# A change to a kernel

A Trainium2 kernel in Tile for eight cores. Each change is traced through the code before it is run; then its result is given, and at the end why.

## The inputs

From the reference program:

~~~python
kernel_name = 'mk_adj_preln_d2_adj_512_28f7ba'
~~~

The reference program's inputs, by name, type and shape, before any split over the cores:

~~~text
x: bfloat16 [128, 128, 512]
adj: bfloat16 [128, 128]
L0_gnn_b: bfloat16 [128]
L1_gnn_Wq: bfloat16 [512, 512]
L1_gnn_bq: bfloat16 [512]
L1_gnn_Wk: bfloat16 [512, 512]
L1_gnn_bk: bfloat16 [512]
L1_gnn_Wv: bfloat16 [512, 512]
L1_gnn_bv: bfloat16 [512]
~~~

## The kernel

This version passes the check below.

~~~python
from concourse import bass, mybir
from concourse.libnrt import get_dma_mask_from_physical, logical_to_physical_core_id
from concourse.masks import make_identity
BF = mybir.dt.bfloat16
F32 = mybir.dt.float32
I32 = mybir.dt.int32
ACT = mybir.ActivationFunctionType
ALU = mybir.AluOpType
AX = mybir.AxisListType
ENG = mybir.EngineType
NCORES = 8
NB = 16
NBATCH = 128
N = 128
D = 512
H = 8
GROUPS = [1, 1, 2, 2, 2, 2, 2, 1, 1, 1, 1]
CHUNKS = (
    [(b, 2, 0, D) for b in range(0, 6, 2)]
    + [(b, 1, 0, D) for b in range(6, 10)]
    + [(b, 1, c, D // 2) for b in range(10, NB) for c in (0, D // 2)]
)
NCH = len(CHUNKS)
TAIL = 13
RUNS = [(b, ch) for b, ch, c0, _ in CHUNKS if c0 == 0]
SAFE_LO, SAFE_HI = 1e-28, 1e28
EPS = 1e-5
def input_shard_spec():
    return {}
def kernel(tc, ins, outs):
    nc = tc.nc
    x, adj = ins["x"], ins["adj"]
    out = outs[0]
    pid = nc.sync.partition_id()
    const_cm = tc.sbuf_pool(name="const", bufs=1)
    const = const_cm.__enter__()
    adj_sb = const.tile([N, N], BF, name="adj_sb")
    wq = const.tile([128, 4, D], BF, name="wq")
    wk = const.tile([128, 4, D], BF, name="wk")
    wv = const.tile([128, 4, D], BF, name="wv")
    rows = const.tile([16, 128], BF, name="rows")
    bvb = const.tile([128, D], BF, name="bvb")
    ident = const.tile([128, 128], BF, name="ident")
    eps = const.tile([128, 1], F32, name="eps")
    adjT = const.tile([128, 128], BF, name="adjT")
    adjT0 = const.tile([128, 128], BF, name="adjT0")
    diag = const.tile([128, 128], BF, name="diag")
    maskT = const.tile([128, 128], BF, name="maskT")
    bias = const.tile([128, 16], F32, name="bias")
    warm = const.tile([128, 512], BF, name="warm")
    recs = const.tile([128, NB, H], F32, name="recs")
    ok = const.tile([128, NB * H], F32, name="ok")
    okc = const.tile([128, 1], F32, name="okc")
    flags = const.tile([128, NCORES], F32, name="flags")
    bq3 = bias[:, 0:4].rearrange("p (m o) -> p m o", o=1)
    bk3 = bias[:, 4:8].rearrange("p (m o) -> p m o", o=1)
    maskT3 = maskT[:].rearrange("p (o i) -> p o i", o=1).broadcast_to([128, 4, 128])
    bvb3 = bvb[:].rearrange("p (h d) -> p h d", h=H)
    with (
        tc.sbuf_pool(name="big", bufs=1) as big,
        tc.sbuf_pool(name="work", bufs=3) as work,
        tc.sbuf_pool(name="grp", bufs=2) as grp,
        tc.psum_pool(name="pmm", bufs=8) as pmm,
    ):
        xall = big.tile([N, NB, D], BF, name="xall")
        recv = [big.tile([N, NCORES - 1, ch, w], BF, name=f"recv{c}") for c, (_, ch, _, w) in enumerate(CHUNKS)]
        def load_x(b, ch):
            nc.sync.dma_start(
                out=xall[:, b : b + ch, :],
                in_=x[bass.ds(pid * ch + b * NCORES, ch), :, :].rearrange("b n d -> n b d"),
            )
        nc.scalar.preload_act_table_set("natural_log_exp_and_others")
        nc.vector.memset(warm[:], 0.0)
        nc.vector.memset(eps[:], EPS)
        nc.vector.memset(rows[:], 0.0)
        nc.vector.memset(flags[:], 1.0)
        def load_x1(b):
            row = x[bass.ds(pid * RUNS[0][1] + b, 1), :, :]
            nc.sync.dma_start(out=xall[:, b, :], in_=row.rearrange("o n d -> (o n) d"))
        wq_in = ins["L1_gnn_Wq"][:, :].rearrange("(k p) n -> p k n", p=128)
        nc.scalar.dma_start(out=wq[:, 0:2, :], in_=wq_in[:, 0:2, :])
        load_x1(0)
        nc.scalar.dma_start(out=adj_sb[:], in_=adj[:, :])
        nc.scalar.dma_start(out=rows[0:4, :], in_=ins["L1_gnn_bq"][:].rearrange("(m p) -> m p", p=128))
        nc.scalar.dma_start(out=rows[4:8, :], in_=ins["L1_gnn_bk"][:].rearrange("(m p) -> m p", p=128))
        nc.scalar.dma_start(out=rows[8:9, :], in_=ins["L0_gnn_b"][:].rearrange("(m p) -> m p", p=128))
        nc.sync.dma_start(out=wq[:, 2:4, :], in_=wq_in[:, 2:4, :])
        load_x1(1)
        nc.sync.dma_start(out=wk[:], in_=ins["L1_gnn_Wk"][:, :].rearrange("(k p) n -> p k n", p=128))
        nc.sync.dma_start(out=wv[:], in_=ins["L1_gnn_Wv"][:, :].rearrange("(k p) n -> p k n", p=128))
        load_x(*RUNS[1])
        nc.sync.dma_start(out=bvb[:], in_=ins["L1_gnn_bv"][:].rearrange("(o n) -> o n", o=1).broadcast_to([128, D]))
        for run in RUNS[2:]:
            load_x(*run)
        make_identity(nc, ident[:])
        xlast = const.tile([128, D], F32, name="xlast")
        vts = []
        for i in range(3):
            vt = const.tile([128, H, 65], BF, name=f"vt{i}")
            nc.gpsimd.memset(vt[:, :, 64:65], 1.0)
            vts.append(vt)
        rmax = const.tile([128, NB], F32, name="rmax")
        rl0 = const.tile([128, NB], F32, name="rl0")
        rstd = const.tile([128, NB], F32, name="rstd")
        nbias = const.tile([128, NB], F32, name="nbias")
        bounds, b0 = [], 0
        for G in GROUPS:
            bounds.append((b0, G))
            b0 += G
        after = [None, None]
        oc_tiles, pms, hs, hTs = {}, {}, {}, {}
        def norm(b0, G):
            st = grp.tile([128, 2, 6], F32, name="st", tag="st")
            mv = grp.tile([128, 2, 2], F32, name="mv", tag="mv")
            sl = slice(b0, b0 + G)
            for i in range(G):
                nc.vector.bn_stats(st[:, i, :], xall[:, b0 + i, :])
                nc.vector.bn_aggr(mv[:, i, :], st[:, i, :])
            lnv = grp.tile([128, 2], F32, name="lnv", tag="lnv")
            nc.scalar.activation(lnv[:, 0:G], mv[:, 0:G, 1], ACT.Ln, bias=eps[:])
            nc.scalar.activation(rstd[:, sl], lnv[:, 0:G], ACT.Exp, scale=-0.5)
            if b0 == 0:
                y = hs[0] = work.tile([128, D], BF, name="h", tag="h", bufs=6)
                nc.vector.tensor_scalar(y[:], xall[:, 0, :], mv[:, 0, 0:1], 0.0, ALU.subtract, ALU.max)
                return nc.vector.tensor_scalar(diag[:], ident[:], rstd[:, 0:1], None, ALU.mult)
            done = nc.vector.scalar_tensor_tensor(nbias[:, sl], mv[:, 0:G, 0], -1.0, rstd[:, sl], ALU.mult, ALU.mult)
            for b in range(b0, b0 + G):
                h = hs[b] = work.tile([128, D], BF, name="h", tag="h", bufs=6)
                nc.scalar.activation(
                    h[:], xall[:, b, :], ACT.Relu, bias=nbias[:, b : b + 1], scale=rstd[:, b : b + 1]
                )
            return done
        def trans_first(hT):
            h = hs[0]
            for half in range(2):
                t = pmm.tile([128, 2, 128], F32, name="t", tag="mm")
                for k in range(2):
                    kk = 2 * half + k
                    nc.tensor.matmul(t[:, k, :], h[:, kk * 128 : (kk + 1) * 128], diag[:], start=True, stop=True)
                if half == 0:
                    after[1] = nc.vector.tensor_copy(hT[:, 0:2, 0, :], t[:])
                else:
                    after[0] = nc.scalar.activation(hT[:, 2:4, 0, :], t[:], ACT.Copy)
        def trans(b, hT, i):
            t = pmm.tile([128, 4, 128], BF, name="t", tag="mm")
            for k in range(4):
                nc.tensor.transpose(t[:, k, :], hs[b][:, k * 128 : (k + 1) * 128], ident[:])
            after[0] = nc.scalar.activation(hT[:, :, i, :], t[:], ACT.Copy)
            local(b, adjT)
        def local(b, adjT):
            h = hs.pop(b)
            a = pmm.tile([128, D], F32, name="a", tag="mm")
            nc.tensor.matmul(a[:], adjT[:], h[:], start=True, stop=True)
            nc.vector.reduce_max(rmax[:, b : b + 1], a[:], AX.X)
            nc.vector.tensor_scalar(rl0[:, b : b + 1], rmax[:, b : b + 1], bias[:, 8:9], 0.0, ALU.add, ALU.max)
        def qk(b0, hT, G, last=False, mid=None):
            qT = grp.tile([128, 4, G, 128], BF, name="qT", tag=f"qT{G}")
            kT = grp.tile([128, 4, G, 128], BF, name="kT", tag=f"kT{G}")
            per = 4 // G
            for mb in range(G):
                for w, dst, b3, bc in ((wq, qT, bq3, 0), (wk, kT, bk3, 4)):
                    ms = list(range(mb * per, mb * per + per))
                    on_dve = dst is qT and G == 1 and not last and (b0 >= TAIL or b0 < 2)
                    parts = [ms]
                    if last:
                        parts = [ms[0:2], ms[2:4]] if dst is qT else [ms[0:2], ms[2:3], ms[3:4]]
                    for part in parts:
                        p = pmm.tile([128, len(part), G, 128], F32, name="p", tag="mm")
                        for mi, m in enumerate(part):
                            for k in range(4):
                                nc.tensor.matmul(
                                    p[:, mi, :, :],
                                    w[:, k, m * 128 : (m + 1) * 128],
                                    hT[:, k, :, :],
                                    start=k == 0,
                                    stop=k == 3,
                                )
                        if mid is not None and mid[0] == (bc, part[-1]):
                            mid[1]()
                        if on_dve:
                            nc.vector.tensor_tensor(
                                dst[:, part[0] : part[-1] + 1].rearrange("p m g n -> p m (g n)"),
                                p[:].rearrange("p m g n -> p m (g n)"),
                                b3[:, part[0] : part[-1] + 1, :].broadcast_to([128, len(part), G * 128]),
                                ALU.add,
                            )
                            continue
                        if dst is kT:
                            nc.scalar.activation(dst[:, part[0] : part[-1] + 1], p[:], ACT.Copy)
                            continue
                        for mi, m in enumerate(part):
                            nc.scalar.activation(dst[:, m], p[:, mi], ACT.Identity, bias=bias[:, m : m + 1])
            return qT, kT
        def vproj(b, i, hT):
            v = vts[b % 3]
            p = pmm.tile([128, H, 64], F32, name="pv", tag="mm")
            for k in range(4):
                nc.tensor.matmul(p[:], hT[:, k, i, :], wv[:, k, :], start=k == 0, stop=k == 3)
            if b == NB - 1:
                nc.scalar.activation(v[:, :, 0:64], p[:], ACT.Copy)
            else:
                after[1] = nc.vector.tensor_tensor(v[:, :, 0:64], p[:], bvb3, ALU.add)
        def scores(b, i, qT, kT):
            pr = work.tile([128, 4, 2, 128], BF, name="pr", tag="pr")
            pm = work.tile([128, 4, 2, 128], BF, name="pm", tag="pm")
            def masked(ms):
                n = 2 * (ms.stop - ms.start)
                nc.vector.tensor_tensor(
                    pm[:, ms].rearrange("p m e i -> p (m e) i"),
                    pr[:, ms].rearrange("p m e i -> p (m e) i"),
                    maskT[:].rearrange("p (o i) -> p o i", o=1).broadcast_to([128, n, 128]),
                    ALU.mult,
                )
            parts = [slice(0, 4)] if b < NB - 1 else [slice(0, 2), slice(2, 4)]
            with tc.high_priority():
                ss = []
                for ms in parts:
                    se = [pmm.tile([128, ms.stop - ms.start, 128], F32, name=f"s{e}", tag="mm") for e in range(2)]
                    ss.append(se)
                    for m in range(ms.start, ms.stop):
                        for e in range(2):
                            r = slice(64 * e, 64 * e + 64)
                            nc.tensor.matmul(
                                se[e][:, m - ms.start, :], kT[r, m, i, :], qT[r, m, i, :], start=True, stop=True
                            )
                for ms, se in zip(parts, ss):
                    for e in range(2):
                        nc.scalar.activation(pr[:, ms, e, :], se[e][:], ACT.Exp, scale=0.125)
                    masked(ms)
            if b == NB - 1:
                xr = xlast
            else:
                xr = work.tile([128, D], F32, name="xr", tag="xr")
                nc.gpsimd.tensor_scalar(xr[:], xall[:, b, :], rl0[:, b : b + 1], None, ALU.add)
            pms[b] = pm, xr
        def weighted(b):
            pm, xr = pms.pop(b)
            v = vts[b % 3]
            r = max(r for r in RUNS if r[0] <= b)
            j = b - r[0]
            if j == 0:
                oc_tiles[r[0]] = work.tile([128, 2, D], BF, name="oc", tag="oc")
            oc = oc_tiles[r[0]]
            mine = [c for c, ch in enumerate(CHUNKS) if ch[0] == r[0]]
            on = work.tile([128, D], F32, name="on", tag="on")
            os = []
            for half in range(2):
                o = pmm.tile([128, 4, 65], F32, name="o", tag="mm")
                os.append(o)
                for hh in range(4):
                    hd = half * 4 + hh
                    nc.tensor.matmul(o[:, hh, :], pm[:, hd // 2, hd % 2, :], v[:, hd, :], start=True, stop=True)
            rcs = [recs[:, b, half * 4 : half * 4 + 4] for half in range(2)]
            for half in range(2):
                nc.vector.reciprocal(rcs[half], os[half][:, :, 64])
            for half in range(2):
                cs = slice(half * 256, half * 256 + 256)
                nc.vector.tensor_tensor(
                    on[:, cs].rearrange("p (h d) -> p h d", h=4),
                    os[half][:, :, 0:64],
                    rcs[half].rearrange("p (h o) -> p h o", o=1).broadcast_to([128, 4, 64]),
                    ALU.mult,
                )
                if b == NB - 1:
                    nc.vector.scalar_tensor_tensor(
                        oc[:, j, cs], on[:, cs], rl0[:, b : b + 1], xr[:, cs], ALU.add, ALU.add
                    )
                elif len(mine) > 1:
                    nc.gpsimd.tensor_tensor(oc[:, j, cs], on[:, cs], xr[:, cs], ALU.add)
            if len(mine) == 1:
                nc.gpsimd.tensor_tensor(oc[:, j, :], on[:], xr[:], ALU.add)
            if j == r[1] - 1:
                exchange(mine, b == NB - 1)
        def send(cc, arm, dst, src, sem):
            rank = arm.logical % NCORES
            ph0 = logical_to_physical_core_id(arm.logical - rank, arm.node_id_4, trn_type="TRN2")
            cc.remote_dma(
                dst,
                src,
                remote_sem=sem,
                pid=ph0 % 8,
                routing_id=arm.pa.rid,
                dma_engine_mask=get_dma_mask_from_physical(arm.pa.phys, ph0),
            )
        def exchange(cs, final):
            b, ch = CHUNKS[cs[0]][0:2]
            oc, r0 = oc_tiles[b], b * NCORES
            nc.sync.dma_start(out=out[r0 : r0 + ch, :, :].rearrange("j n d -> n j d"), in_=oc[:, 0:ch, :])
            if final:
                safety()
            for arm in tc.SwitchCoreId([ENG.Pool, ENG.SP]):
                rank = arm.logical % NCORES
                if rank == 0 and cs[0] == 0:
                    cc.wait_entry_barrier(synchronizes=[])
                for c in cs:
                    _, _, c0, w = CHUNKS[c]
                    cols = slice(c0, c0 + w)
                    if rank == 0:
                        cc.wait_inc(cc.sems[c], recv_total, acquire=[recv[c][:]])
                        nc.sync.dma_start(
                            out=out[r0 + ch : r0 + ch * NCORES, :, cols].rearrange("j n d -> n j d"),
                            in_=recv[c][:].rearrange("p s j d -> p (s j) d"),
                        )
                    else:
                        send(cc, arm, recv[c][:, rank - 1, :, :], oc[:, 0:ch, cols], cc.sems[c])
                if final:
                    if rank == 0:
                        cc.wait_inc(cc.sems[NCH], recv_total, acquire=[flags[:]])
                    else:
                        send(cc, arm, flags[:, rank : rank + 1], okc[:], cc.sems[NCH])
        def safety():
            okc2 = const.tile([128, 2], F32, name="okc2")
            for n, (lo, hi) in enumerate(((0, TAIL), (TAIL, NB))):
                rall = recs[:, lo:hi, :].rearrange("p b h -> p (b h)")
                okn = ok[:, lo * H : hi * H]
                nc.vector.tensor_scalar(okn, rall, 1.0 / SAFE_HI, None, ALU.is_ge)
                nc.vector.scalar_tensor_tensor(okn, rall, 1.0 / SAFE_LO, okn, ALU.is_le, ALU.mult)
                nc.vector.tensor_reduce(okc2[:, n : n + 1], okn, AX.X, ALU.min)
            nc.vector.tensor_tensor(okc[:], okc2[:, 0:1], okc2[:, 1:2], ALU.mult)
        recv_total = 3 * 16 + 4 * 8
        with (
            tc.collective(
                replica_groups=[list(range(NCORES))],
                shared_outs=[r[:] for r in recv] + [flags[:]],
                sems=NCH + 1,
            ) as cc,
            tc.manual_schedule(engines={ENG.PE, ENG.SP}),
        ):
            wp = pmm.tile([128, 512], F32, name="wp", tag="mm")
            for _ in range(13):
                nc.tensor.matmul(wp[:], warm[:, 0:128], warm[:], start=True, stop=True)
            norm(*bounds[0])
            def setup():
                tp = pmm.tile([128, 512], BF, name="tp", tag="mm")
                nc.tensor.transpose(tp[:, 0:128], adj_sb[:], ident[:])
                nc.tensor.transpose(tp[:, 128:144], rows[:], ident[0:16, 0:16])
                with tc.issue_after(normed[1].ins):
                    nc.vector.tensor_copy(bias[:], tp[:, 128:144])
                    nc.vector.tensor_copy(adjT[:], tp[:, 0:128])
                    nc.vector.tensor_scalar(maskT[:], tp[:, 0:128], 0.0, None, ALU.not_equal)
                nc.gpsimd.tensor_scalar(adjT0[:], adjT[:], rstd[:, 0:1], None, ALU.mult)
            normed = [2, None]
            def ahead(g):
                while normed[0] < len(bounds) and bounds[normed[0]][0] < sum(bounds[g]) + 3:
                    with tc.issue_after(after[0].ins):
                        if g == 0:
                            with tc.issue_after(normed[1].ins):
                                norm(*bounds[normed[0]])
                        else:
                            with tc.issue_after(after[1].ins):
                                norm(*bounds[normed[0]])
                    normed[0] += 1
            def new_hT(g):
                G = bounds[g][1]
                hTs[g] = grp.tile([128, 4, G, 128], BF, name="hT", tag=f"hT{G}")
            new_hT(0)
            trans_first(hTs[0])
            with tc.issue_after(after[0].ins), tc.issue_after(after[1].ins):
                normed[1] = norm(*bounds[1])
            for g, (b0, G) in enumerate(bounds):
                hT = hTs.pop(g)
                last = b0 == NB - 1
                mid = ((0, 3), setup) if g == 0 else None
                pend = [b for b in (b0 - 2, b0 - 1) if b in pms]
                if last:
                    mid = (4, 1), lambda: (vproj(b0, 0, hT), weighted(pend.pop()))
                elif G == 2 and len(pend) == 2:
                    mid = (4, 1), lambda: weighted(pend.pop(0))
                qT, kT = qk(b0, hT, G, last, mid)
                if b0 == 8:
                    nc.gpsimd.tensor_tensor(xlast[:], xall[:, NB - 1, :], bvb[:], ALU.add)
                nxt = []
                if g + 1 < len(bounds):
                    new_hT(g + 1)
                    nxt = [(bounds[g + 1][0] + i, hTs[g + 1], i) for i in range(bounds[g + 1][1])]
                if len(pend) == 1 and not last:
                    weighted(pend.pop())
                if g == 0:
                    trans(*nxt.pop())
                    local(0, adjT0)
                if not last:
                    vproj(b0, 0, hT)
                if pend:
                    weighted(pend.pop(0))
                if G == 1:
                    for a in nxt:
                        trans(*a)
                    if pend:
                        weighted(pend.pop(0))
                    scores(b0, 0, qT, kT)
                else:
                    if len(nxt) > 1:
                        trans(*nxt.pop(0))
                    vproj(b0 + 1, 1, hT)
                    for a in nxt:
                        trans(*a)
                    scores(b0, 0, qT, kT)
                    scores(b0 + 1, 1, qT, kT)
                ahead(g)
            weighted(NB - 1)
            fl = const.tile([128, NCORES], F32, name="fl")
            nc.vector.tensor_tensor(fl[:], flags[:], okc[:].broadcast_to([128, NCORES]), ALU.mult)
            fb = const.tile([128, NCORES], BF, name="fb")
            nc.vector.tensor_copy(fb[:], fl[:])
            ones = const.tile([128, 1], BF, name="ones")
            nc.vector.memset(ones[:], 1.0)
            fp = pmm.tile([128, 512], F32, name="fp", tag="mm")
            nc.tensor.matmul(fp[0:1, 0:NCORES], ones[:], fb[:], start=True, stop=True)
            fsum = const.tile([1, 1], F32, name="fsum")
            nc.vector.reduce_sum(fsum[:], fp[0:1, 0:NCORES], AX.X)
            nit = const.tile([1, 1], I32, name="nit")
            nc.vector.tensor_scalar(nit[:], fsum[:], float(128 * NCORES), float(NBATCH), ALU.is_lt, ALU.mult)
    niter = nc.values_load(nit[0:1, 0:1], min_val=0, max_val=NBATCH)
    with (
        tc.sbuf_pool(name="fb", bufs=1) as sb,
        tc.psum_pool(name="fps", bufs=1) as pp,
    ):
        with tc.If(niter != 0), tc.For_i(0, NBATCH, 1) as it:
            xb = sb.tile([128, D], BF, name="xb")
            nc.sync.dma_start(out=xb[:], in_=x[bass.ds(it, 1), :, :].rearrange("o n d -> (o n) d"))
            st = sb.tile([128, 6], F32, name="st")
            mv = sb.tile([128, 2], F32, name="mv")
            nc.vector.bn_stats(st[:], xb[:])
            nc.vector.bn_aggr(mv[:], st[:])
            lnv = sb.tile([128, 1], F32, name="lnv")
            rs = sb.tile([128, 1], F32, name="rs")
            nb = sb.tile([128, 1], F32, name="nb")
            nc.scalar.activation(lnv[:], mv[:, 1:2], ACT.Ln, bias=eps[:])
            nc.scalar.activation(rs[:], lnv[:], ACT.Exp, scale=-0.5)
            nc.vector.scalar_tensor_tensor(nb[:], mv[:, 0:1], -1.0, rs[:], ALU.mult, ALU.mult)
            h = sb.tile([128, D], BF, name="h")
            nc.scalar.activation(h[:], xb[:], ACT.Relu, bias=nb[:], scale=rs[:])
            t = pp.tile([128, 4, 128], BF, name="t")
            for k in range(4):
                nc.tensor.transpose(t[:, k, :], h[:, k * 128 : (k + 1) * 128], ident[:])
            hT = sb.tile([128, 4, 128], BF, name="hT")
            nc.vector.tensor_copy(hT[:], t[:])
            a = pp.tile([128, D], F32, name="a")
            nc.tensor.matmul(a[:], adjT[:], h[:], start=True, stop=True)
            rm = sb.tile([128, 1], F32, name="rm")
            rl = sb.tile([128, 1], F32, name="rl")
            nc.vector.reduce_max(rm[:], a[:], AX.X)
            nc.vector.tensor_scalar(rl[:], rm[:], bias[:, 8:9], 0.0, ALU.add, ALU.max)
            qkT = []
            for nm, w, b3 in (("q", wq, bq3), ("k", wk, bk3)):
                p = pp.tile([128, 4, 128], F32, name="p" + nm)
                for m in range(4):
                    for k in range(4):
                        nc.tensor.matmul(
                            p[:, m, :], w[:, k, m * 128 : (m + 1) * 128], hT[:, k, :], start=k == 0, stop=k == 3
                        )
                d = sb.tile([128, 4, 128], BF, name="T" + nm)
                nc.vector.tensor_tensor(d[:], p[:], b3.broadcast_to([128, 4, 128]), ALU.add)
                qkT.append(d)
            qT, kT = qkT
            p = pp.tile([128, D], F32, name="pvv")
            for k in range(4):
                nc.tensor.matmul(p[:], hT[:, k, :], wv[:, k, :], start=k == 0, stop=k == 3)
            v = sb.tile([128, D], BF, name="v")
            nc.vector.tensor_tensor(v[:], p[:], bvb[:], ALU.add)
            madd = sb.tile([128, 128], F32, name="madd")
            nc.vector.tensor_scalar(madd[:], adj_sb[:], 0.0, -1e9, ALU.is_equal, ALU.mult)
            s = pp.tile([128, 2, 4, 128], F32, name="s")
            for m in range(4):
                for e in range(2):
                    r = slice(64 * e, 64 * e + 64)
                    nc.tensor.matmul(s[:, e, m, :], qT[r, m, :], kT[r, m, :], start=True, stop=True)
            sm = sb.tile([128, 8, 128], F32, name="sm")
            nc.vector.scalar_tensor_tensor(
                sm[:],
                s[:].rearrange("p e m j -> p (e m) j"),
                0.125,
                madd[:].rearrange("p (o j) -> p o j", o=1).broadcast_to([128, 8, 128]),
                ALU.mult,
                ALU.add,
            )
            mx = sb.tile([128, 8], F32, name="mx")
            nc.vector.tensor_reduce(mx[:], sm[:], AX.X, ALU.max)
            nc.vector.tensor_tensor(
                sm[:], sm[:], mx[:].rearrange("p (h o) -> p h o", o=1).broadcast_to([128, 8, 128]), ALU.subtract
            )
            pe = sb.tile([128, 8, 128], BF, name="pe")
            nc.scalar.activation(pe[:], sm[:], ACT.Exp)
            den = sb.tile([128, 8], F32, name="den")
            nc.vector.reduce_sum(den[:], pe[:], AX.X)
            nc.vector.reciprocal(den[:], den[:])
            pt = pp.tile([128, 8, 128], BF, name="pt")
            for hh in range(8):
                nc.tensor.transpose(pt[:, hh, :], pe[:, hh, :], ident[:])
            pT = sb.tile([128, 8, 128], BF, name="pT")
            nc.vector.tensor_copy(pT[:], pt[:])
            o = pp.tile([128, 4, 2, 64], F32, name="o", tag="a")
            for m in range(4):
                for e in range(2):
                    hd = 2 * m + e
                    nc.tensor.matmul(o[:, m, e, :], pT[:, e * 4 + m, :], v[:, hd * 64 : hd * 64 + 64], start=True, stop=True)
            on = sb.tile([128, 4, 2, 64], F32, name="on")
            for e in range(2):
                nc.vector.tensor_tensor(
                    on[:, :, e, :],
                    o[:, :, e, :],
                    den[:, e * 4 : e * 4 + 4].rearrange("p (m o) -> p m o", o=1).broadcast_to([128, 4, 64]),
                    ALU.mult,
                )
            ob = sb.tile([128, D], BF, name="ob")
            nc.vector.scalar_tensor_tensor(
                ob[:], xb[:], rl[:], on[:].rearrange("p m e d -> p (m e d)"), ALU.add, ALU.add
            )
            nc.sync.dma_start(out=out[bass.ds(it, 1), :, :].rearrange("o n d -> (o n) d"), in_=ob[:])
    const_cm.__exit__(None, None, None)
~~~

## The check

Each version is built for the chip and then run in the instruction-level simulator with its race detector on. The run must end, and the outputs must be finite and agree with the reference within bounds. A version can fail by a data race, a semaphore race, a deadlock, NaN or inf, wrong values, a read of memory that it has not written, or a refusal by the build. The simulator fills memory that was never written with NaN and refuses most reads of bytes that still belong to an earlier tile. Tile gives a tile its slot at its first write; tiles of one tag take their slots in the order in which the code first writes them, while other ready work may be reordered; a deadlock over slots is found when the kernel is built.

## Change 1, to the kernel above

~~~diff
--- before.py
+++ after.py
@@ -75,7 +75,7 @@
         nc.vector.memset(rows[:], 0.0)
         nc.vector.memset(flags[:], 1.0)
         def load_x1(b):
-            row = x[bass.ds(pid * RUNS[0][1] + b, 1), :, :]
+            row = x[bass.ds(pid * 2 + b // 2 * 2 * NCORES + b % 2, 1), :, :]
             nc.sync.dma_start(out=xall[:, b, :], in_=row.rearrange("o n d -> (o n) d"))
         wq_in = ins["L1_gnn_Wq"][:, :].rearrange("(k p) n -> p k n", p=128)
         nc.scalar.dma_start(out=wq[:, 0:2, :], in_=wq_in[:, 0:2, :])
@@ -88,7 +88,8 @@
         load_x1(1)
         nc.sync.dma_start(out=wk[:], in_=ins["L1_gnn_Wk"][:, :].rearrange("(k p) n -> p k n", p=128))
         nc.sync.dma_start(out=wv[:], in_=ins["L1_gnn_Wv"][:, :].rearrange("(k p) n -> p k n", p=128))
-        load_x(*RUNS[1])
+        load_x1(2)
+        load_x1(3)
         nc.sync.dma_start(out=bvb[:], in_=ins["L1_gnn_bv"][:].rearrange("(o n) -> o n", o=1).broadcast_to([128, D]))
         for run in RUNS[2:]:
             load_x(*run)
@@ -115,7 +116,7 @@
             sl = slice(b0, b0 + G)
             for i in range(G):
                 nc.vector.bn_stats(st[:, i, :], xall[:, b0 + i, :])
-                nc.vector.bn_aggr(mv[:, i, :], st[:, i, :])
+                done = nc.vector.bn_aggr(mv[:, i, :], st[:, i, :])
             lnv = grp.tile([128, 2], F32, name="lnv", tag="lnv")
             nc.scalar.activation(lnv[:, 0:G], mv[:, 0:G, 1], ACT.Ln, bias=eps[:])
             nc.scalar.activation(rstd[:, sl], lnv[:, 0:G], ACT.Exp, scale=-0.5)
@@ -123,7 +124,7 @@
                 y = hs[0] = work.tile([128, D], BF, name="h", tag="h", bufs=6)
                 nc.vector.tensor_scalar(y[:], xall[:, 0, :], mv[:, 0, 0:1], 0.0, ALU.subtract, ALU.max)
                 return nc.vector.tensor_scalar(diag[:], ident[:], rstd[:, 0:1], None, ALU.mult)
-            done = nc.vector.scalar_tensor_tensor(nbias[:, sl], mv[:, 0:G, 0], -1.0, rstd[:, sl], ALU.mult, ALU.mult)
+            nc.vector.scalar_tensor_tensor(nbias[:, sl], mv[:, 0:G, 0], -1.0, rstd[:, sl], ALU.mult, ALU.mult)
             for b in range(b0, b0 + G):
                 h = hs[b] = work.tile([128, D], BF, name="h", tag="h", bufs=6)
                 nc.scalar.activation(
@@ -146,11 +147,12 @@
             for k in range(4):
                 nc.tensor.transpose(t[:, k, :], hs[b][:, k * 128 : (k + 1) * 128], ident[:])
             after[0] = nc.scalar.activation(hT[:, :, i, :], t[:], ACT.Copy)
-            local(b, adjT)
-        def local(b, adjT):
+            if b > 1:
+                local(b)
+        def local(b):
             h = hs.pop(b)
             a = pmm.tile([128, D], F32, name="a", tag="mm")
-            nc.tensor.matmul(a[:], adjT[:], h[:], start=True, stop=True)
+            nc.tensor.matmul(a[:], adjT[:] if b else adjT0[:], h[:], start=True, stop=True)
             nc.vector.reduce_max(rmax[:, b : b + 1], a[:], AX.X)
             nc.vector.tensor_scalar(rl0[:, b : b + 1], rmax[:, b : b + 1], bias[:, 8:9], 0.0, ALU.add, ALU.max)
         def qk(b0, hT, G, last=False, mid=None):
@@ -227,6 +229,10 @@
                     for e in range(2):
                         nc.scalar.activation(pr[:, ms, e, :], se[e][:], ACT.Exp, scale=0.125)
                     masked(ms)
+            if b:
+                residual(b, pm)
+            return pm
+        def residual(b, pm):
             if b == NB - 1:
                 xr = xlast
             else:
@@ -336,19 +342,15 @@
                 nc.tensor.transpose(tp[:, 128:144], rows[:], ident[0:16, 0:16])
                 with tc.issue_after(normed[1].ins):
                     nc.vector.tensor_copy(bias[:], tp[:, 128:144])
-                    nc.vector.tensor_copy(adjT[:], tp[:, 0:128])
+                    after[1] = nc.vector.tensor_copy(adjT[:], tp[:, 0:128])
                     nc.vector.tensor_scalar(maskT[:], tp[:, 0:128], 0.0, None, ALU.not_equal)
                 nc.gpsimd.tensor_scalar(adjT0[:], adjT[:], rstd[:, 0:1], None, ALU.mult)
             normed = [2, None]
             def ahead(g):
                 while normed[0] < len(bounds) and bounds[normed[0]][0] < sum(bounds[g]) + 3:
                     with tc.issue_after(after[0].ins):
-                        if g == 0:
-                            with tc.issue_after(normed[1].ins):
-                                norm(*bounds[normed[0]])
-                        else:
-                            with tc.issue_after(after[1].ins):
-                                norm(*bounds[normed[0]])
+                        with tc.issue_after(after[1].ins):
+                            normed[1] = norm(*bounds[normed[0]])
                     normed[0] += 1
             def new_hT(g):
                 G = bounds[g][1]
@@ -368,21 +370,28 @@
                     mid = (4, 1), lambda: weighted(pend.pop(0))
                 qT, kT = qk(b0, hT, G, last, mid)
                 if b0 == 8:
-                    nc.gpsimd.tensor_tensor(xlast[:], xall[:, NB - 1, :], bvb[:], ALU.add)
+                    with tc.issue_after(after[0].ins):
+                        nc.gpsimd.tensor_tensor(xlast[:], xall[:, NB - 1, :], bvb[:], ALU.add)
                 nxt = []
                 if g + 1 < len(bounds):
                     new_hT(g + 1)
                     nxt = [(bounds[g + 1][0] + i, hTs[g + 1], i) for i in range(bounds[g + 1][1])]
                 if len(pend) == 1 and not last:
                     weighted(pend.pop())
-                if g == 0:
-                    trans(*nxt.pop())
-                    local(0, adjT0)
                 if not last:
                     vproj(b0, 0, hT)
                 if pend:
                     weighted(pend.pop(0))
-                if G == 1:
+                if g == 0:
+                    trans(*nxt.pop())
+                    pm = scores(b0, 0, qT, kT)
+                    after[1] = normed[1]
+                    ahead(g)
+                    with tc.issue_after(normed[1].ins):
+                        local(0)
+                        local(1)
+                    residual(0, pm)
+                elif G == 1:
                     for a in nxt:
                         trans(*a)
                     if pend:
@@ -396,7 +405,8 @@
                         trans(*a)
                     scores(b0, 0, qT, kT)
                     scores(b0 + 1, 1, qT, kT)
-                ahead(g)
+                if g:
+                    ahead(g)
             weighted(NB - 1)
             fl = const.tile([128, NCORES], F32, name="fl")
             nc.vector.tensor_tensor(fl[:], flags[:], okc[:].broadcast_to([128, NCORES]), ALU.mult)
~~~

### Trace

**Step 1. Hunks.**
1. `load_x1` row index becomes `pid * 2 + b // 2 * 2 * NCORES + b % 2`.
2. `load_x(*RUNS[1])` becomes `load_x1(2)`, `load_x1(3)`, writing `xall` slots 2 and 3.
3. `norm` returns the last `bn_aggr` instead of the `nbias` instruction, except for block 0.
4. `trans` calls `local(b)` only for `b > 1`; `local` picks `adjT` or `adjT0` itself.
5. `scores` returns `pm`; the `xr` and `pms` part becomes `residual`.
6. `setup` stores the `adjT` copy in `after[1]`; `ahead` always uses `after[1]` and updates `normed[1]`.
7. The `xlast` add sits under `issue_after(after[0].ins)`.
8. In trip g = 0 the order becomes vproj, trans, scores, ahead, local(0), local(1), residual(0). PSUM tag `mm` sees a new first-write order.
9. `ahead(g)` at the loop's end is skipped for g = 0.

**Step 2. Do the loads fetch the right rows?** b = 0 gives 2·pid, b = 1 gives 2·pid+1, b = 2 gives 2·pid+16, b = 3 gives 2·pid+17. The removed call was `load_x(2, 2)`, whose start is `pid * ch + b * NCORES` = 2·pid+16 with two rows. Both agree, and the highest row here is 14+17 = 31 of 128. `xall[:, b, :]` is [128, 512], matching the rearranged row. `exchange` for run 2 starts at `r0` = 16, unchanged. The rows are right.

**Step 3. Is `done` always bound, and does anything need the later point?** For (1,1) the loop runs once, and for (2,2) twice, so `done` is an instruction. For block 0 the early return still gives the `diag` instruction. Users of `normed[1]` are `issue_after` blocks, which only add ordering edges on that instruction's engine, VectorE. Data order for `nbias` to the Relu activation comes from tile tracking of `nbias[:, sl]`, not from `done`. An earlier anchor loses no data dependency.

**Step 4. Trip g = 0 by hand.** `qk(0, …)` has per = 4 and one part [0..3]. After the q matmuls, `mid` equals (0, 3), so `setup` runs: `tp` is transposed, then `bias`, `adjT` and `maskT` are copied, then `adjT0` is made on GpSimd from SBUF operands. The q evacuation, on VectorE because b0 < 2, follows and reads `bias`, already written in code order. Next comes k, then `vproj(0, 0, hT)`, which sets `after[1]`. `trans(1, hTs[1], 0)` transposes `hs[1]`, made by `norm(*bounds[1])`, and sets `after[0]`; with b = 1 no local follows.

`scores(0, …)` skips `residual` since `if b:` is false. `after[1] = normed[1]` is the `bn_aggr` of block 1. `ahead(0)`: 2 < 0+1+3 holds, so `norm(2, 2)` runs and `normed[1]` becomes the `bn_aggr` of block 3; then 4 < 4 fails.

`local(0)` pops `hs[0]`, last needed by `trans_first`; `local(1)` pops `hs[1]`, already transposed. Each pop happens once.

**Step 5. Does `residual(0, pm)` read `rl0` before it is written?** It reads `rl0[:, 0:1]` in the GpSimd add. `local(0)` writes that column before it in code order. For b = 1, `scores(1)` in trip 1 calls `residual(1)`, and `rl0[:, 1]` came from `local(1)` in trip 0. For b = 2 and 3, `trans` in trip 1 calls `local`, before `scores` in trip 2. For b = 15, `xr = xlast` and `weighted` reads `rl0[:, 15]` after `trans(15)`. Every column is written first.

**Step 6. Is block 0's local product still scaled?** `hs[0]` holds relu(x − mean) without rstd. `adjT[:] if b else adjT0[:]` picks `adjT0` = adjT · rstd[:, 0] per row for b = 0, so the contraction over the row partition includes rstd. The values match the earlier code.

**Step 7. Is `pms[0]` present when wanted?** Trip 1 forms `pend` from (−1, 0); `residual(0, pm)` executed `pms[b] = pm, xr` at the end of trip 0. `weighted(0)` then uses `vts[0]`, filled by `vproj(0)`. A pm tile waits one trip among three slots. Nothing is missing.

**Step 8. Can slots of `mm` deadlock?** First writes: wp, t, t, p(q), tp, p(k), pv, t(trans 1), then s0, s1, a(0), a(1), and then p(q) of trip 1. The ninth, s0, waits for wp, which has only matmul users. The tenth and eleventh wait for the two `trans_first` copies; the twelfth and thirteenth for readers of tiles first written before them, such as the three `tp` copies and the q evacuation.

a(0) and a(1) are freed by `reduce_max`, now held behind the `bn_aggr` of block 3. That waits for the load of `xall[:, 3, :]`, queued on SP near the start, and for `st`/`mv` slots. Those slots are two deep: `norm(2, 2)` is the third use and needs block 0's readers, all early in code. None of these depends on a(0), a(1) or any later PSUM tile. No cycle forms.

**Step 9. Do the new edges point backward, and does tag `h` fit?** Bias, adjT and mask copies follow the block 1 `bn_aggr`; `norm(2, 2)` follows that same one on VectorE, and the `trans(1)` copy on ScalarE; the locals follow the block 3 `bn_aggr`. Each target was traced before its source, so code order satisfies every edge. Live `h` tiles now reach h0 to h3 before the locals, four of six. In trip 1, h2 and h3 are popped before `ahead(1)` makes h4 and h5.

**Step 10. `ahead` afterwards.** In trip 1, 4 < 5 gives `norm(4, 2)`; 6 < 5 fails. `after[1]` is the `vproj(1)` add. In trip 4, (6,2): 10 < 11 gives `norm(10, 2)`. In trip 10, `normed[0]` is 11 and nothing runs. The ScalarE evacuation for b = 15 does not touch `after[1]`.

**Step 11. The `xlast` add.** `after[0]` is a ScalarE instruction and the add is on GpSimd, so the block adds no edge here. The SBUF reads of `xall` slot 15 and `bvb` are still tracked from their loads. The wrapper is inert.

**Step 12. Engine and PSUM rules.** `local` uses a fresh `a` tile, one bank, with `start=True`; the Trainium skill's page on PSUM says such a matmul clears bits only in its own bank and quadrants, so neighbours are safe. GpSimd touches only SBUF. Scores keep separate tiles per row half, so row tiles do not share a bank. No buffer grows.

**Step 13. Weighing.** The riskiest new access is `residual(0, pm)` reading `rl0[:, 0]` after the deferred local; it closes on `local(0)` standing before it in the same trip. The riskiest order is the delayed release of a(0) and a(1), which closes on the block 3 `bn_aggr` needing an early load and `st`/`mv` slots whose readers are early in code. No fault remains, and a pass is expected.

Verdict before the run: it passes the check (chance of passing: 88 in 100).

### Result

The version passed the check.

## Why change 1 passed

A near version read memory that it had not written, or went out of bounds:

~~~text
concourse.bass_interp.WorkerFailure: Worker process crashed during simulation: 1 (exit code 1), 2 (exit code 1), 3 (exit code 1), 4 (exit code 1), 5 (exit code 1), 6 (exit code 1), 7 (exit code 1), 8 (exit code 1)
Worker 1 raised RuntimeError: Attempt to read data for sbuf tensor rl0_190 (id: 49) accessed memory that's uninitialized
(The other workers' errors are in this exception's `raised`, and on stderr.)
~~~

From that version to this one:

~~~diff
--- before.py
+++ after.py
@@ -230,4 +230,8 @@
                         nc.scalar.activation(pr[:, ms, e, :], se[e][:], ACT.Exp, scale=0.125)
                     masked(ms)
+            if b:
+                residual(b, pm)
+            return pm
+        def residual(b, pm):
             if b == NB - 1:
                 xr = xlast
@@ -381,5 +385,5 @@
                 if g == 0:
                     trans(*nxt.pop())
-                    scores(b0, 0, qT, kT)
+                    pm = scores(b0, 0, qT, kT)
                     after[1] = normed[1]
                     ahead(g)
@@ -387,4 +391,5 @@
                         local(0)
                         local(1)
+                    residual(0, pm)
                 elif G == 1:
                     for a in nxt:
~~~

The easiest break is block 0's residual. `residual` runs `nc.gpsimd.tensor_scalar(xr[:], xall[:, b, :], rl0[:, b : b + 1], None, ALU.add)`, and `rl0[:, 0:1]` is written only by `local(0)`. The change moves `local(0)` behind `scores` and `ahead(g)` in trip g = 0, so the read has to move too. It does: `if b:` skips the residual inside `scores` for block 0, and `residual(0, pm)` stands after `local(0)` and `local(1)`.

The near version shows what these lines prevent. There `scores(b0, 0, qT, kT)` still contained the `xr` add, traced before `local(0)`, and the message reports an uninitialized read of `rl0_190`. The message does not name the instruction, but block 0's add is the only read of `rl0` whose place differs between the two versions.

The deciding rule comes from the way Tile traces accesses: a reader depends on writers already traced, so a later writer gives it no wait.

The other columns hold. Column 1 is written in trip 0 and read by `scores` in trip 1. Columns 2 and 3 are written by `trans` in trip 1 and read in trip 2. The new ordering of the VectorE instructions of `local(0)` and `local(1)` behind block 3's `bn_aggr` closes no slot cycle, because that instruction needs no later PSUM tile.

On a chip. No chip run of this version is shown, and a pass in the simulator leaves that open.

The trace in hindsight. Step 5 decided it: it asked whether `residual(0, pm)` reads `rl0` early and closed on `local(0)` standing before it in the same trip, exactly the order the near version lacked. Recounted, the first writes of step 8, the `ahead` trips of steps 4 and 10, the four live `h` tiles of step 9 and the row indices of step 2 all agree with the code. The pass settles the doubt over the delayed release of the two `a` tiles, as far as the build and simulator go.

To carry over. When a producer call is moved later in a Tile kernel, find every reader of the column it writes and check that each is still traced after it, including readers hidden inside helpers such as `scores`.
